# A change to a kernel

A Trainium2 kernel in raw Bass. Each change is traced through the code before it is run; then its result is given, and at the end why.

## The inputs

The reference program's inputs, by name, type and shape:

~~~text
x: float32 [4, 256, 256]
ctx_2048: float32 [4, 1601, 256]
pos_BxS2: int32 [4, 1601]
itok_BxS_4096_4607: int32 [4, 256]
mask_BxS2_bk0: bool [4, 1601]
L0_attn_qn_g: float32 [256]
L0_attn_qn_b: float32 [256]
L0_attn_kvn_g: float32 [256]
L0_attn_kvn_b: float32 [256]
L0_attn_Wq: float32 [256, 256]
L0_attn_bq: float32 [256]
L0_attn_Wkv: float32 [256, 512]
L0_attn_bkv: float32 [512]
L0_attn_Wo: float32 [256, 256]
L0_attn_bo: float32 [256]
L0_attn_ln_g: float32 [16]
L0_attn_ln_b: float32 [16]
L0_ffn_w_fc: float32 [1024, 256]
L0_ffn_w_proj: float32 [256, 1024]
L1_attn_norm_scale: float32 [256]
L1_attn_conv_w: float32 [256, 1, 4]
L1_attn_conv_b: float32 [256]
L1_attn_in_proj_w: float32 [768, 256]
L1_attn_dt_bias: float32 [256]
L1_attn_head_mix: float32 [16, 16]
L1_attn_out_proj_w: float32 [256, 256]
L1_xattn_Wq: float32 [2048, 256]
L1_xattn_Wk: float32 [512, 256]
L1_xattn_Wv: float32 [512, 256]
L1_xattn_Wo: float32 [256, 2048]
L1_xattn_q_norm_w: float32 [128]
L1_xattn_k_norm_w: float32 [128]
L1_ffn_w_gate: float32 [256, 8]
L1_ffn_wi_0: float32 [8, 256, 128]
L1_ffn_wi_1: float32 [8, 256, 128]
L1_ffn_wo: float32 [8, 128, 256]
~~~

## The kernel

This version passes the check below. Parts that the changes do not touch are left out, as marked.

~~~python
import math
from contextlib import ExitStack
import numpy as np
import concourse.bass as bass
from concourse import mybir
ALU = mybir.AluOpType
ACT = mybir.ActivationFunctionType
F32 = mybir.dt.float32
BF16 = mybir.dt.bfloat16
F16 = mybir.dt.float16
I32 = mybir.dt.int32
U32 = mybir.dt.uint32
U8 = mybir.dt.uint8
AX_X = mybir.AxisListType.X
P = 128
BATCH, SEQ, DM = 4, 256, 256
QT = SEQ // P
TILES = BATCH * QT
TOK = BATCH * SEQ
DC = DM // P
CTX = 1601
HEADS = 16
HD0 = DM // HEADS
FF = 4 * DM
FC = FF // P
MASKED = -1.0e30
class Stage:
# ... lines 28 to 36 left out
    def sb(self, name, shape, dt=F32):
        return self.ctx.enter_context(self.nc.sbuf_tensor(f"{self.name}_{name}", shape, dt))
    def banks(self):
        return self.ctx.enter_context(self.nc.psum_tensor(f"{self.name}_banks", [P, 8, 512], F32))
    def sem(self, name):
        s = self.ctx.enter_context(self.nc.semaphore(f"{self.name}_{name}"))
        self.numbers.append(s.num)
        return s
    def rewind(self):
# ... lines 46 to 51 left out
        for first, end in runs:
            self.nc.all_engine_barrier(sems_to_clear=range(first, end))
def chain(engine, sem):
    done = [0]
    def link(ins):
        done[0] += 1
        ins.then_inc(sem, 1)
        engine.wait_ge(sem, done[0])
    return link
def row_means(nc, link, stats, mean_var):
    for t in range(TILES):
        last = nc.vector.bn_aggr(mean_var[:, t, :], stats[:, t, :])
    link(last)
def bcast(ap, axis, n):
    shape = list(ap.shape)
    shape.insert(axis, n)
    return ap.unsqueeze(axis).to_broadcast(shape)
def self_attention(nc, x, const, a, w, kept):
    with Stage(nc, "self") as st:
        sb, sem = st.sb, st.sem
        ps = st.banks()
        PAD = 32
# ... lines 74 to 79 stand in the diff
        w_o = sb("w_o", [P, QT, GROUPS, DM])
# ... lines 81 to 86 stand in the diff
        causal = sb("causal", [P, SEQ])
        ones = sb("ones", [P, PAD + HD0])
        stats = const["stats"]
        mean_var = sb("mean_var", [P, TILES, 2])
        rs = sb("rs", [P, 4, TILES])
        size = sb("size", [P, 3, TILES])
        xn = sb("xn", [P, TILES, DM])
        qin_t = sb("qin_t", [P, DC, TOK])
        kvin_t = sb("kvin_t", [P, DC, TOK])
# ... lines 96 to 104 stand in the diff
        padded = sb("padded", [P, 2, 2 * HEADS, PAD])
        q_t = sb("q_t", [P, GROUPS, TOK])
        k_t = sb("k_t", [P, GROUPS, TOK])
        sm = sb("sm", [P, 3, 4, WIDE])
        mx = sb("mx", [P, 4, QT, 4])
        inv = sb("inv", [P, P])
# ... lines 111 to 119 stand in the diff
        places_loaded = sem("places_loaded")
        fc_loaded, fc_summed, fc_spread = sem("fc_loaded"), sem("fc_summed"), sem("fc_spread")
        dve_step, rs_ready, rs_done = sem("dve_step"), sem("rs_ready"), sem("rs_done")
# ... lines 123 to 128 stand in the diff
        scores_ready, mx_ready, lowered, probs_ready = sem("scores_ready"), sem("mx_ready"), sem("lowered"), sem("probs_ready")
        probs_t, pt_ready, pv_done, att_ready = sem("probs_t"), sem("pt_ready"), sem("pv_done"), sem("att_ready")
        out_ready, out_taken = sem("out_ready"), sem("out_taken")
        with nc.Block() as block:
            @block.sync
            def _(sp):
                sp.dma_start(x[:], w["x"].rearrange("b (t p) d -> p (b t) d", p=P)).then_inc(x_loaded, 16)
                sp.dma_start(ident[:], w["ident"]).then_inc(x_loaded, 16)
                for dst, src in (
# ... lines 138 to 141 left out
                    (w_qk[:, :, 0:DM], w["Wq"].rearrange("(c p) n -> p c n", p=P)),
                    (w_qk[:, :, DM:2 * DM], w["Wkv"][:, 0:DM].rearrange("(c p) n -> p c n", p=P)),
                    (w_v[:], w["Wkv"][:, DM:2 * DM].rearrange("(c p) n -> p c n", p=P)),
                    (b_qk[:, 0:DM], w["bq"].partition_broadcast(P)),
                    (b_qk[:, DM:2 * DM], w["bkv"][0:DM].partition_broadcast(P)),
                    (b_v[:], w["bkv"][DM:2 * DM].partition_broadcast(P)),
                    (wave[:, 0], w["cos"]),
                    (wave[:, 1], w["sin"]),
                ):
                    sp.dma_start(dst, src).then_inc(loaded, 16)
                sp.dma_start(causal[:], w["causal"]).then_inc(late_loaded, 16)
                sp.dma_start(b_o[:], w["bo"].partition_broadcast(P)).then_inc(late_loaded, 16)
                sp.dma_start(kept["where"][:], a["positions"][0]).then_inc(places_loaded, 16)
                sp.dma_start(kept["freq"][:], a["c_cross_freq"].partition_broadcast(P)).then_inc(places_loaded, 16)
                sp.dma_start(raw_fc.rearrange("p (c n) -> p c n", c=DC), w["fc"].rearrange("(c p) n -> p c n", p=P)).then_inc(fc_loaded, 16)
                sp.wait_ge(zeroed, 1)
                for j in range(4):
                    for n, col in enumerate(("ln_g", "ln_b")):
                        sp.dma_start(ln_cols[PAD * j:PAD * j + HD0, n:n + 1], w[col].rearrange("(d o) -> d o", o=1)).then_inc(cols_loaded, 16)
                for j in range(4):
                    for q in range(QT):
                        sp.dma_start(w_o[PAD * j + HD0 * q:PAD * j + HD0 * (q + 1), q],
                                     w["Wo"].rearrange("(g j d) n -> j d g n", j=4, d=HD0)[j]).then_inc(out_loaded, 16)
            @block.gpsimd
            def _(gp):
# ... lines 167 to 189 stand in the diff
                nc.vector.memset(half_pi[:], math.pi / 2)
                nc.vector.memset(ones[:, 0:HD0], 0.0)
                nc.vector.memset(ones[:, HD0:2 * HD0], 1.0)
                nc.vector.memset(ones[:, 2 * HD0:], 0.0)
                nc.vector.memset(all_ones[:], 1.0)
                link(nc.vector.memset(one_row[:], 0.0))
                nc.vector.memset(one_row[0:1], 1.0).then_inc(one_ready, 1)
                nc.vector.memset(padded[:], 0.0)
# ... lines 198 to 206 left out
                nc.vector.tensor_scalar(size[:, 1, :], size[:, 1, :], float(DM) * float(HD0) ** -0.5, None, ALU.mult).then_inc(size_ready, 1)
                ve.wait_ge(rs_done, 1)
                link(nc.vector.reciprocal(rs[:, 2, :], rs[:, 1, :]))
                for t in range(TILES):
                    nc.vector.tensor_scalar(xn[:, t, :], x[:, t, :], mean_var[:, t, 0:1], rs[:, 2, t:t + 1],
                                            ALU.subtract, ALU.mult).then_inc(xn_ready, 1)
                nc.vector.tensor_copy(ident_b[:], ident[:]).then_inc(ident_ready, 1)
                ve.wait_ge(loaded, 16 * 12)
                for b in range(BATCH):
                    ve.wait_ge(xt_ready, b + 1)
                    for c in range(DC):
# ... lines 218 to 258 stand in the diff
                link(nc.vector.reciprocal(fc_per[:], fc_per[:]))
                tern_fc = const["tern_fc"][:].rearrange("p c n -> p (c n)")
                nc.vector.tensor_scalar(below, raw_fc, fc_per[:, 0:1], -0.5, ALU.mult, ALU.is_lt)
                link(nc.vector.tensor_scalar(tern_fc, raw_fc, fc_per[:, 0:1], 0.5, ALU.mult, ALU.is_gt))
                nc.vector.tensor_tensor(tern_fc, tern_fc, below, ALU.subtract)
                def mask(u):
# ... lines 265 to 267 left out
                    for t in range(QT):
                        span = slice(t * P, t * P + (t + 1) * P)
                        for i in range(4):
                            last = nc.vector.tensor_tensor_reduce(sm[:, u % 3, i, span], ps[:, 4 + i, span], causal[:, SEQ - (t + 1) * P:SEQ],
                                                                  1.0, 3.0 * MASKED, ALU.add, ALU.max, mx[:, u % 4, t, i:i + 1])
                        last.then_inc(mx_ready, 1)
                def normalise(u):
                    b, g = divmod(u, GROUPS)
                    ve.wait_ge(pv_done, u + 1)
                    link(nc.vector.reciprocal(inv[:], ps[:, 3, P:2 * P]))
                    nc.vector.tensor_tensor(att[:, g, b * P:(b + 1) * P], ps[:, 3, 0:P], inv[:], ALU.mult).then_inc(att_ready, 1)
# ... lines 279 to 292 stand in the diff
                    if k >= 2 * GROUPS - 1 and k % GROUPS == GROUPS - 1:
                        add_out(k // GROUPS - 1)
                    if 0 <= k - 3 < UNITS_SELF:
                        normalise(k - 3)
            @block.scalar
            def _(ac):
# ... lines 299 to 304 left out
                for b in range(BATCH):
                    for t in range(QT * b, QT * (b + 1)):
                        last = nc.scalar.activation(turn[:, t], wave[:, :, t % QT, :], ACT.Identity, scale=size[:, 2, t:t + 1])
                        last.then_inc(turn_ready, 1)
                    ac.wait_ge(kvin_ready, b + 1)
                    for c in range(DC):
# ... lines 311 to 321 stand in the diff
                    ac.wait_ge(padded_t, t + 1)
                    bank = ps[:, 2 * (t % 2):2 * (t % 2) + 2, :].rearrange("p a (g n) -> p a g n", g=4)
                    if t == 0:
                        ac.wait_ge(cols_loaded, 16 * 8)
                    for n, turned in enumerate((q_t, k_t)):
                        last = nc.scalar.activation(turned[:, :, t * P:(t + 1) * P], bank[:, n], ACT.Identity, bias=ln_cols[:, 1:2],
                                                    scale=ln_cols[:, 0:1])
                    last.then_inc(qkt_ready, 1)
                def take_values(t):
                    ac.wait_ge(qkv_ready, t + 1)
                    nc.scalar.copy(v[:, HD0 + t * HEADS * PAD:HD0 + (t + 1) * HEADS * PAD].rearrange("p (h d) -> p h d", h=HEADS)[:, :, 0:HD0], ps[:, 6 + t % 2, 0:DM].rearrange("p (h d) -> p h d", h=HEADS)).then_inc(v_taken, 1)
                def spread_size():
# ... lines 334 to 352 stand in the diff
                    nc.scalar.activation(flat, flat, ACT.Exp, scale=float(HD0) ** -0.5).then_inc(probs_ready, 1)
                def copy_pt(u):
                    ac.wait_ge(probs_t, u + 1)
                    if u >= 2:
                        ac.wait_ge(pv_done, u - 1)
                    nc.scalar.copy(p_t[:, u % 2, :], ps[:, 0:3, :].rearrange("p a n -> p (a n)")).then_inc(pt_ready, 1)
# ... lines 359 to 364 left out
            def _(pe):
                for b in range(BATCH):
                    pe.wait_ge(xn_ready, 2 * b + 2)
# ... lines 368 to 370 left out
                                                       xn[:, b * QT + q, c * P:(c + 1) * P], ident[:])
                    last.then_inc(xt_ready, 1)
                def project(t):
                    pe.wait_ge(qin_ready, t // QT + 1)
                    pe.wait_ge(kvin_ready, t // QT + 1)
                    if t >= 2:
                        pe.wait_ge(qk_taken, t - 1)
                        pe.wait_ge(v_taken, t - 1)
                    tok = slice(t * P, (t + 1) * P)
# ... lines 380 to 391 stand in the diff
                    if t >= 2:
                        pe.wait_ge(qkt_ready, t - 1)
                    for g in range(8):
                        last = nc.tensor.transpose(ps[:, 2 * (t % 2) + g // 4, g % 4 * P:(g % 4 + 1) * P],
                                                   padded[:, t % 2, 4 * g:4 * g + 4, :].rearrange("p h d -> p (h d)"), ident[:])
                    last.then_inc(padded_t, 1)
                pe.wait_ge(loaded, 16 * 12)
# ... lines 399 to 410 stand in the diff
                    b, g = divmod(u, GROUPS)
                    if u >= 1:
                        pe.wait_ge(mx_ready, QT * u)
                    for t in range(QT):
                        for i in range(4):
                            rows = slice(PAD * i, PAD * (i + 1))
# ... lines 417 to 419 left out
                def turn_probs(u):
# ... lines 421 to 423 left out
                    for i in range(4):
                        for t in range(QT):
                            for c in range(t + 1):
                                to = i * SEQ + t * P if c == 0 else 4 * SEQ + i * P
                                last = nc.tensor.transpose(ps[:, to // 512, to % 512:to % 512 + P],
                                                           sm[:, u % 3, i, (t + c) * P:(t + c + 1) * P], ident[:])
                    last.then_inc(probs_t, 1)
                def weigh(u):
# ... lines 432 to 437 left out
                    for s in range(2):
                        for c, q in ((0, 0), (0, 1), (1, 1)):
                            for i in range(4):
                                at = i * SEQ + q * P if c == 0 else 4 * SEQ + i * P
                                room = HD0 * (1 - q)
                                if s == 0:
                                    room += PAD * (HEADS * (QT * b + c) + 4 * g + i)
                                weight = v[:, room:room + PAD] if s == 0 else ones[:, room:room + PAD]
                                last = nc.tensor.matmul(ps[PAD * i:PAD * (i + 1), 3, s * P:(s + 1) * P], weight, p_t[:, u % 2, at:at + P],
# ... lines 447 to 480 left out
def memory_attention(nc, x, const, a, w, kept):
    with Stage(nc, "memory") as st:
        sb, sem = st.sb, st.sem
        ps = st.banks()
# ... lines 485 to 503 left out
        p_t = [sb(f"p_t_{part}", [P, 2, 4, P], BF16) for part in ("hi", "lo")]
# ... lines 505 to 509 left out
        xn_ready, xt_ready, xnt_hi, xnt_lo = sem("xn_ready"), sem("xt_ready"), sem("xnt_hi"), sem("xnt_lo")
# ... lines 511 to 534 left out
        def turned_probs(t, g):
            n = TURNS * t + g
            if g < TURNS - 1:
                return ps[:, 4 + n % 2, :].rearrange("p (c n) -> p c n", c=4), slice(0, P), slice(0, 4)
            return ps[0:CTX_REST, 4 + n % 2, 0:P].unsqueeze(1), slice(0, CTX_REST), slice(0, 1)
        with nc.Block() as block:
            @block.sync
            def _(sp):
# ... lines 543 to 562 left out
                for row in range(BATCH):
                    sp.dma_start(flags[:, row], a["mask_BxS2_bk0"][row].partition_broadcast(P)).then_inc(mask_loaded, 16)
# ... lines 565 to 567 left out
                for gain, src in ((k_gain, "k_norm_w"), (q_gain, "q_norm_w")):
                    sp.dma_start(gain[:, 0, :], w[src].partition_broadcast(P)).then_inc(gains_loaded, 16)
                    sp.dma_start(gain[:, 1, 0:H2], w[src][H2:HD].partition_broadcast(P)).then_inc(gains_loaded, 16)
                    sp.dma_start(gain[:, 1, H2:HD], w[src][0:H2].partition_broadcast(P)).then_inc(gains_loaded, 16)
# ... lines 572 to 580 left out
            def _(gp):
# ... lines 582 to 587 left out
                def plain_rest(b):
# ... lines 589 to 591 left out
                    nc.gpsimd.tensor_tensor(ctx[1][:, b % 2], raw[:, b % 2], ctx[0][:, b % 2], ALU.subtract).then_inc(plain_lo, 1)
                bar(0)
                plain_rest(0)
                for b in range(1, BATCH):
# ... lines 596 to 599 left out
                    nc.gpsimd.tensor_tensor(ctx_t[1][:, b % 2], raw_t[:, b % 2], ctx_t[0][:, b % 2], ALU.subtract).then_inc(turned_lo, 1)
                    plain_rest(b)
            @block.vector
            def _(ve):
                link = chain(ve, dve_step)
# ... lines 605 to 608 left out
                for t in range(TILES):
                    nc.vector.tensor_scalar(xn[:, t, :], x[:, t, :], mean_var[:, t, 0:1], rs[:, 1, t:t + 1],
                                            ALU.subtract, ALU.mult).then_inc(xn_ready, 1)
                def lower_rows(b):
                    ve.wait_ge(xnt_hi, b + 1)
                    tok = slice(b * SEQ, (b + 1) * SEQ)
                    nc.vector.tensor_tensor(xn_t[1][:, :, tok], ps[:, 4 + b, :].rearrange("p (c n) -> p c n", c=DC), xn_t[0][:, :, tok],
                                            ALU.subtract).then_inc(xnt_lo, 1)
# ... lines 617 to 619 left out
                for i, (s, n) in enumerate(CHUNKS):
                    ve.wait_ge(turned_loaded[0], 16)
                    ve.wait_ge(first_hi, i + 1)
                    nc.vector.tensor_tensor(ctx_t[1][:, 0, :, s:s + n], raw_t[:, 0, :, s:s + n], ctx_t[0][:, 0, :, s:s + n],
                                            ALU.subtract).then_inc(first_lo, 1)
# ... lines 625 to 635 left out
                def rest(t, g):
# ... lines 637 to 639 left out
                    nc.vector.tensor_tensor(p_t[1][rows, n % 2, some, :], part, p_t[0][rows, n % 2, some, :], ALU.subtract).then_inc(pt_lo, 1)
# ... lines 641 to 650 left out
                def piece_rest(i):
                    ve.wait_ge(piece_hi, i + 1)
                    nc.vector.tensor_tensor(piece_part(i, 1), piece_raw(i), piece_part(i, 0), ALU.subtract).then_inc(piece_lo, 1)
# ... lines 654 to 675 left out
            def _(ac):
# ... lines 677 to 694 left out
                def high(t, g):
# ... lines 696 to 700 left out
                    nc.scalar.copy(p_t[0][rows, n % 2, some, :], part).then_inc(pt_hi, 1)
# ... lines 702 to 732 left out
            def _(pe):
                for b in range(BATCH):
                    pe.wait_ge(xn_ready, 2 * b + 2)
# ... lines 736 to 756 left out
                def turn(t, g):
# ... lines 758 to 794 left out
def ternary_ffn(nc, x, const, a):
    with Stage(nc, "ffn") as st:
        sb, sem = st.sb, st.sem
        ps = st.banks()
# ... lines 799 to 819 left out
        squares = sb("squares", [P, 2, FF], BF16)
# ... lines 821 to 835 left out
        squared, hvar_ready, hvar_done = sem("squared"), sem("hvar_ready"), sem("hvar_done")
        h_clipped, h_t, hhi_ready, hlo_ready = sem("h_clipped"), sem("h_t"), sem("hhi_ready"), sem("hlo_ready")
        down_ready, added = sem("down_ready"), sem("added")
        with nc.Block() as block:
# ... lines 840 to 843 left out
            def _(gp):
# ... lines 845 to 847 left out
                def centre(t):
                    gp.wait_ge(h_ready, t + 1)
                    nc.gpsimd.tensor_scalar(hmean[:, t:t + 1], hsum[:, t:t + 1], -1.0 / FF, None, ALU.mult).then_inc(mean_ready, 1)
                def deviate(t):
                    gp.wait_ge(hvar_ready, t + 1)
                    nc.gpsimd.tensor_tensor(hvar[:, 1, t:t + 1], hvar[:, 0, t:t + 1], half[:, 0:1], ALU.pow).then_inc(hvar_done, 1)
# ... lines 854 to 859 left out
            def _(ve):
# ... lines 861 to 865 left out
                def lower_rows(b):
                    ve.wait_ge(hi_ready, b + 1)
                    tok = slice(b * SEQ, (b + 1) * SEQ)
                    nc.vector.tensor_tensor(rows_lo[:, :, tok], ps[:, 4 + b, :].rearrange("p (c n) -> p c n", c=DC),
                                            rows_hi[:, :, tok], ALU.subtract).then_inc(lo_ready, 1)
# ... lines 871 to 889 left out
                nc.vector.tensor_scalar(mean_size[:], ps[:, 2, 0:1], 1.0 / (FF * DM), None, ALU.mult).then_inc(size_taken, 1)
# ... lines 891 to 898 left out
                nc.vector.tensor_tensor(flat, flat, below[:], ALU.subtract).then_inc(proj_ready, 1)
# ... lines 900 to 907 left out
                def vary(t):
                    ve.wait_ge(squared, t + 1)
                    nc.vector.tensor_scalar(hvar[:, 0, t:t + 1], hsq[:, t:t + 1], 1.0 / FF, 1e-6, ALU.mult, ALU.add).then_inc(hvar_ready, 1)
                def h_rest(t):
                    ve.wait_ge(hhi_ready, t + 1)
                    nc.vector.tensor_tensor(h_lo[:, t % 2], ps[:, 4:6, :].rearrange("p a (c n) -> p (a c) n", n=P),
                                            h_hi[:, t % 2], ALU.subtract).then_inc(hlo_ready, 1)
# ... lines 915 to 937 left out
            def _(ac):
# ... lines 939 to 946 left out
                def gelu(t):
                    ac.wait_ge(up_ready, t + 1)
                    if t >= 2:
                        ac.wait_ge(squared, t - 1)
# ... lines 951 to 953 left out
                def centre(t):
                    ac.wait_ge(mean_ready, t + 1)
                    if t >= 3:
                        ac.wait_ge(h_t, t - 2)
                    nc.scalar.activation(off[:, t % 3, :], h[:, t % 2, :], ACT.Identity, bias=hmean[:, t:t + 1]).then_inc(off_ready, 1)
                def square(t):
                    if t >= 2:
                        ac.wait_ge(squared, t - 1)
                    nc.scalar.activation(squares[:, t % 2, :], h[:, t % 2, :], ACT.Square, bias=hmean[:, t:t + 1],
                                         accum_out=hsq[:, t:t + 1]).then_inc(squared, 1)
# ... lines 964 to 986 left out
            def _(pe):
# ... lines 988 to 1005 left out
                def turn(t):
# ... lines 1007 to 1044 left out
def gated_scan(nc, x, const, a, w, kept, first_row):
    with Stage(nc, "scan") as st:
        sb, sem = st.sb, st.sem
        ps = st.banks()
# ... lines 1049 to 1087 left out
        v_taken, swap_taken, v_turned, gate_ready = sem("v_taken"), sem("swap_taken"), sem("v_turned"), sem("gate_ready")
# ... lines 1089 to 1091 left out
        xn_ready, normed_added = sem("xn_ready"), sem("normed_added")
# ... lines 1093 to 1101 left out
        def first(ap):
# ... lines 1103 to 1105 left out
        with nc.Block() as block:
            @block.sync
            def _(sp):
# ... lines 1109 to 1114 left out
                ):
                    sp.dma_start(dst, src).then_inc(loaded, 16)
                sp.dma_start(ctx_t[:], a["ctx_t"][0].rearrange("(c p) n -> p c n", p=P)).then_inc(ctx_loaded, 16)
            @block.gpsimd
            def _(gp):
# ... lines 1120 to 1124 left out
                nc.gpsimd.memset(first(keep_row[:])[:, :, 0:1], 0.0).then_inc(masks_ready, 1)
# ... lines 1126 to 1138 left out
                gp.wait_ge(xn_ready, TILES)
# ... lines 1140 to 1150 left out
            def _(ve):
# ... lines 1152 to 1157 left out
                for t in range(TILES):
                    nc.vector.tensor_scalar(xr[:, t, :], x[:, t, :], mean_var[:, t, 0:1], rs[:, 1, t:t + 1],
                                            ALU.subtract, ALU.mult).then_inc(xr_ready, 1)
# ... lines 1161 to 1179 left out
                for t in range(TILES):
                    nc.vector.tensor_scalar(xn[:, t, :], x[:, t, :], mean_var[:, t, 0:1], rs[:, 3, t:t + 1],
                                            ALU.subtract, ALU.mult).then_inc(xn_ready, 1)
# ... lines 1183 to 1187 left out
                def take_v(c):
                    wait_projected(c, "v")
                    nc.vector.tensor_tensor(by_row(v_in[:, c, :]), by_row(projected(c, "v")), bcast(cos[:], 1, BATCH), ALU.mult).then_inc(v_taken, 1)
# ... lines 1191 to 1195 left out
                def fall(c):
# ... lines 1197 to 1200 left out
                    nc.vector.tensor_tensor(chunks(since[:, c, :]), chunks(decay[:, c, :]),
                                            chunks(decay[:, c, :])[:, :, 0:1].to_broadcast([P, RUNS, CHUNK]),
                                            ALU.subtract).then_inc(since_ready, 1)
# ... lines 1204 to 1254 left out
            def _(ac):
# ... lines 1256 to 1268 left out
                for h in range(2):
                    for c in range(DC):
                        rows = slice(PAIR_ROWS * h, PAIR_ROWS * (h + 1))
                        ac.wait_ge(conv_done, DC * h + c + 1)
                        nc.scalar.activation(xs[:, c, h * 512:(h + 1) * 512], acc[:, c, rows].rearrange("p b n -> p (b n)"), ACT.Silu,
                                             bias=conv_b[:, c:c + 1]).then_inc(xs_ready, 1)
# ... lines 1275 to 1279 left out
                for c in range(DC):
                    ac.wait_ge(dt_exp, c + 1)
                    nc.scalar.activation(dt[:, c, :], dt[:, c, :], ACT.Ln, bias=1.0).then_inc(dt_ln, 1)
# ... lines 1283 to 1298 left out
            def _(pe):
# ... lines 1300 to 1306 left out
                def project(j, n):
                    c, name = PROJECTED[j]
                    wt, col = {"dt": (w_in, 0), "v": (w_in, DM), "swap": (w_swap, 0), "gate": (w_in, 2 * DM)}[name]
# ... lines 1310 to 1326 left out
                pe.wait_ge(v_taken, 2)
# ... lines 1328 to 1349 left out
QH, KVH, HD = 16, 4, 128
# ... lines 1351 to 1364 left out
STEPS = KT
# ... lines 1366 to 1387 left out
def pass_at(slot, late):
    h, rest = divmod(slot - late, STEPS)
# ... lines 1390 to 1400 left out
def ctx_span(chunk):
    first = max(4 * chunk - QT, 0)
    return slice(first * P, min((4 * chunk + 4 - QT) * P, CTX))
def half_tables(engine, tab, gain, cos, sin, s):
    cols, n = slice(s * H2, (s + 1) * H2), cos.shape[1]
# ... lines 1406 to 1408 left out
def count_turns(link, engine, angle, turns, where_f, where, freq):
    wide = list(angle.shape)
# ... lines 1411 to 1420 left out
def cross_attention(nc, x, const, a, w, kept, first_row, experts):
    with Stage(nc, "cross") as keep:
        sb = keep.sb
# ... lines 1424 to 1434 left out
        with Stage(nc, "cross_w") as st:
            ps = st.banks()
            row = st.sb("row", [P, TILES, DM])
# ... lines 1438 to 1442 left out
            with nc.Block() as block:
# ... lines 1444 to 1466 left out
                def _(ve):
# ... lines 1468 to 1472 left out
                    for t in range(TILES):
                        nc.vector.tensor_scalar(row[:, t, :], x[:, t, :], mean_var[:, t, 0:1], rs[:, 2, t:t + 1],
                                                ALU.subtract, ALU.mult).then_inc(row_ready, 1)
# ... lines 1476 to 1482 left out
def cross_stream(nc, x, const, a, w, experts, w_q, w_kv, w_o, k_gain, q_gain, freq, ones, less, half, eps, own_t, in_t, ctx_t,
                 where, where_f, angle, turns, sin, k_tab, q_tab, raw):
    with Stage(nc, "stream") as st:
        sb, sem = st.sb, st.sem
        ps = st.banks()
# ... lines 1488 to 1492 left out
        squares = sb("squares", [P, 4, HD], BF16)
        by_cos = sb("by_cos", [P, 2, 4, HD])
        by_sin = sb("by_sin", [P, 2, 4, HD])
# ... lines 1496 to 1512 left out
        projected, squared, v_taken, taken = sem("projected"), sem("squared"), sem("v_taken"), sem("taken")
# ... lines 1514 to 1521 left out
        where_loaded, pool_step, turns_ready, angle_step, angle_ready = (sem(s) for s in ("where_loaded", "pool_step", "turns_ready", "angle_step", "angle_ready"))
# ... lines 1523 to 1575 left out
        def turned_heads(u):
# ... lines 1577 to 1591 left out
        with nc.Block() as block:
# ... lines 1593 to 1623 left out
            def _(pe):
# ... lines 1625 to 1665 left out
                def turn(u):
                    pe.wait_ge(normed_ready, u + 1)
                    wait_bank6("turn", u)
# ... lines 1669 to 1697 left out
                def weigh(step):
# ... lines 1699 to 1701 left out
                    if n == 0 and t == 0:
                        pe.wait_ge(v_taken, 2 * NCH * (g + 1))
# ... lines 1704 to 1754 left out
            def _(ac):
# ... lines 1756 to 1769 left out
                def square(u, n):
                    ac.wait_ge(projected, part_at[(u, n)] + 1)
                    if part_at[(u, n)] >= 1:
                        ac.wait_ge(squared, part_at[(u, n)])
                    if u >= 2:
                        ac.wait_ge(var_ready, u - 1)
                    heads, some = projected_heads(u, n), part_tiles(u, n)
                    for h in range(some.start, some.stop):
                        last = nc.scalar.activation(squares[:, h, :], heads[:, h - some.start, :], ACT.Square, accum_out=ss[:, u % 2, h:h + 1])
                    last.then_inc(squared, 1)
                def vary(u, n):
                    heads = slice(0, width(u))
                    if u >= 2:
                        ac.wait_ge(rms_ready, u - 1)
                    ac.wait_ge(squared, part_at[(u, n)] + 1)
                    nc.scalar.activation(var[:, u % 2, heads], ss[:, u % 2, heads], ACT.Identity, bias=eps[:, 0:1],
                                         scale=1.0 / HD).then_inc(var_ready, 1)
                def take_values(u, n):
                    g, i, chunk = unit(u)
                    tiles = tiles_of(chunk)[part_tiles(u, n)]
                    if g >= 2:
                        ac.wait_ge(weighed, STEPS * (HALVES * (g - 2) + 1) + tiles.stop)
                    nc.scalar.copy(v[:, g % 2, tiles.start:tiles.stop, :], projected_values(u, n)).then_inc(v_taken, 1)
                def high(u):
# ... lines 1794 to 1800 left out
                    nc.scalar.copy(place(0, u), turned_heads(u)).then_inc(hi_ready, 1)
# ... lines 1802 to 1845 left out
            def _(gp):
# ... lines 1847 to 1879 left out
                for slot in SLOTS:
# ... lines 1881 to 1886 left out
                    for b in range(1, BATCH):
                        at = slot - last_use(b, 0) + 36
                        if at == 0:
# ... lines 1890 to 1893 left out
                            nc.gpsimd.tensor_tensor(angle[:], bcast(where_f[:], 2, H2), bcast(freq[:], 1, KT), ALU.mult).then_inc(turns_ready, 1)
# ... lines 1895 to 1907 left out
            def _(ve):
# ... lines 1909 to 1928 left out
                def accumulate_rest(step):
# ... lines 1930 to 1934 left out
                    rest = acc[:, (h + 1) % 2, :]
                    if t == REST + 1:
                        ve.wait_ge(sum_ready, h)
                        nc.vector.tensor_tensor(rest, room(step - 1), room(step), ALU.add).then_inc(rest_ready, 1)
                    else:
                        ve.wait_ge(rest_ready, t - REST - 1)
                        nc.vector.tensor_tensor(rest[0:r], rest[0:r], room(step)[0:r], ALU.add).then_inc(rest_ready, 1)
                def take_top(h):
                    ve.wait_ge(most_turned, h + 1)
                    nc.vector.tensor_reduce(top[:], turned_most.rearrange("p (c n) -> p c n", c=4), AX_X, ALU.max).then_inc(top_ready, 1)
                def place_top(h):
# ... lines 1946 to 1948 left out
                    nc.vector.tensor_tensor(tops[:], bcast(const["ident_b"][:], 1, 4), bcast(top[:], 2, P), ALU.mult).then_inc(tops_ready, 1)
                def rotate(u, n):
                    g, i, chunk = unit(u)
                    b, k = divmod(g, KVH)
                    heads, some = projected_heads(u, n), part_tiles(u, n)
                    if k == 0 and b >= 1:
                        if i < QT:
                            ve.wait_ge(q_tab_ready, 2 * b)
                        else:
                            ve.wait_ge(k_tab_ready, 2 * (NCH * (b - 1) + chunk + 1))
                    ve.wait_ge(squared, part_at[(u, n)] + 1)
                    if i >= QT:
                        ve.wait_ge(v_taken, keys_at[(u, n)] + 1)
                    if u >= 2:
                        ve.wait_ge(normed_ready, u - 1)
                    if i < QT:
                        tab = [bcast(f[:, i, :], 1, REP) for f in q_tab]
                    else:
                        tiles = tiles_of(chunk)[some]
                        tab = [f[:, tiles.start:tiles.stop, :] for f in k_tab]
                    nc.vector.tensor_tensor(by_cos[:, u % 2, some], heads, tab[0], ALU.mult)
                    nc.vector.tensor_tensor(by_sin[:, u % 2, some], heads, tab[1], ALU.mult).then_inc(taken, 1)
                def low(u):
                    ve.wait_ge(hi_ready, u + 1)
                    nc.vector.tensor_tensor(place(1, u), turned_heads(u), place(0, u), ALU.subtract).then_inc(lo_ready, 1)
                def att_low(h):
                    ve.wait_ge(att_hi, h + 1)
                    nc.vector.tensor_tensor(att[1][:], ps[:, 2 + h % HALVES, :].rearrange("p (h q) -> p h q", h=PAIR), att[0][:],
                                            ALU.subtract).then_inc(att_lo, 1)
                def invert(h):
                    n = h % HALVES
                    ve.wait_ge(sum_ready, h + 1)
                    nc.vector.reciprocal(inv[:, 4 * n:4 * n + 4], ps[:, 6, 0:4]).then_inc(inv_ready, 1)
                    ve.wait_ge(inv_ready, h + 1)
# ... lines 1983 to 1997 left out
                for slot in SLOTS:
# ... lines 1999 to 2022 left out
                    if g == GROUPS - 1 and late in (12, 15, 18):
                        some = slice(512 * (late // 3 - 4), 512 * (late // 3 - 3))
                        ve.wait_ge(pair_hi, 1)
                        nc.vector.tensor_tensor(in_t[1][:].rearrange("p c n -> p (c n)")[:, some], spare[:, some],
                                                in_t[0][:].rearrange("p c n -> p (c n)")[:, some], ALU.subtract).then_inc(pair_lo, 1)
# ... lines 2028 to 2050 left out
def expert_ffn(nc, x, const, a, w, first_row, out):
    with Stage(nc, "moe") as st:
        sb, sem = st.sb, st.sem
        ps = st.banks()
# ... lines 2055 to 2078 left out
        first = [first_pair(tile[:]) for tile in first_row["in_t"]]
# ... lines 2080 to 2088 left out
        xn_ready, xt_ready, xnt_ready, xnt_lo = sem("xn_ready"), sem("xt_ready"), sem("xnt_ready"), sem("xnt_lo")
# ... lines 2090 to 2365 left out
~~~

## The check

Each version is built for the chip and then run in the instruction-level simulator with its race detector on. The run must end, and the outputs must be finite and agree with the reference within bounds. A version can fail by a data race, a semaphore race, a deadlock, NaN or inf, wrong values, a read of memory that it has not written, or a refusal by the build. The simulator fills memory that was never written with NaN and refuses most reads of bytes that still belong to an earlier tile. The race detector takes semaphore waits and drains, with what follows from them, as order. Queue order serves between TensorE's matmuls and transposes, except in the row-tile case below; on another engine it does not order a compute instruction's write after an earlier compute instruction's read, whatever the distance. It also counts as data races, when nothing orders them, two engines on one PSUM bank and 32-partition quadrant, reads included; two matmuls from different row tiles of one tiling mode into one bank and quadrant; and two Pool instructions in which different Q7 cores both read or both write the same 16 partitions, the cores being counted from each operand's start partition. A wait on an engine's compute instruction covers its earlier compute instructions. Most reads of SBUF or PSUM bytes last written under another tensor's name are refused, padding included.

## Change 1, to the kernel above

~~~diff
--- before.py
+++ after.py
@@ -74,6 +74,8 @@
         GROUPS = HEADS // 4
         UNITS_SELF = BATCH * GROUPS
         WIDE = P + SEQ
+        PLAIN_BIAS = 3
+        PAD_BEHIND = 5
         ident, ident_b, half_pi = const["ident"], const["ident_b"], const["half_pi"]
         w_qk = sb("w_qk", [P, DC, 2 * DM])
         w_v = sb("w_v", [P, DC, DM])
@@ -81,6 +83,8 @@
         b_qk = sb("b_qk", [P, 2 * DM])
         b_v = sb("b_v", [P, DM])
         b_o = sb("b_o", [P, DM])
+        b_rows = sb("b_rows", [P, 3 * DM], BF16)
+        picks = sb("picks", [P, P], BF16)
         gains = sb("gains", [P, 4, DC])
         ln_cols = sb("ln_cols", [P, 2])
         wave = sb("wave", [P, 2, QT, HD0 // 2])
@@ -96,9 +100,8 @@
         one_row = sb("one_row", [P, P])
         v = sb("v", [P, HD0 + TILES * HEADS * PAD])
         turn = sb("turn", [P, TILES, 2, HD0 // 2])
-        by_cos = sb("by_cos", [P, 2 * HEADS, HD0 // 2, 2])
-        by_sin = sb("by_sin", [P, 2 * HEADS, HD0 // 2, 2])
-        rot = sb("rot", [P, 2, 2 * HEADS, HD0])
+        by_cos = sb("by_cos", [P, 2, 2 * HEADS, HD0 // 2, 2])
+        by_sin = sb("by_sin", [P, 2, 2 * HEADS, HD0 // 2, 2])
         squares = sb("squares", [P, 2 * HEADS, HD0])
         hstat = sb("hstat", [P, 2, 4, 2 * HEADS])
         hinv = sb("hinv", [P, 2, 2 * HEADS])
@@ -111,9 +114,13 @@
         p_t = sb("p_t", [P, 2, 4 * WIDE])
         att = sb("att", [P, GROUPS, BATCH * P])
         x_loaded, loaded, late_loaded, out_loaded = sem("x_loaded"), sem("weights_loaded"), sem("causal_loaded"), sem("out_weights_loaded")
+        pool_step, bias_rows = sem("pool_step"), sem("bias_rows")
         bias_added, zeroed, ident_ready = sem("bias_added"), sem("zeroed"), sem("ident_ready")
-        raw_fc = sm[:].rearrange("p u i n -> p (u i n)")[:, 0:DC * FF]
+        flat_sm = sm[:].rearrange("p u i n -> p (u i n)")
+        raw_fc = flat_sm[:, 0:DC * FF]
+        rot = flat_sm[:, DC * FF:DC * FF + 3 * 2 * DM].rearrange("p (s h d) -> p s h d", s=3, h=2 * HEADS)
         below = p_t[:].rearrange("p u n -> p (u n)")[:, 0:DC * FF]
+        rest = p_t[:].rearrange("p u n -> p (u n)")[:, DC * FF:DC * FF + 3 * DM]
         all_ones = sb("all_ones", [P, P])
         fc_size = sb("fc_size", [P, 1])
         fc_per = sb("fc_per", [P, 1])
@@ -123,6 +130,7 @@
         size_ready, size_done, turn_ready = sem("size_ready"), sem("size_done"), sem("turn_ready")
         xn_ready, xt_ready, qin_ready, kvin_ready = sem("xn_ready"), sem("xt_ready"), sem("qin_ready"), sem("kvin_ready")
         qkv_ready, qk_taken, v_taken, one_ready = sem("qkv_ready"), sem("qk_taken"), sem("v_taken"), sem("one_ready")
+        waved, turned_heads = sem("waved"), sem("turned_heads")
         rot_ready, squared, hvar_ready, hrs_done, hinv_ready = sem("rot_ready"), sem("squared"), sem("hvar_ready"), sem("hrs_done"), sem("hinv_ready")
         cols_loaded = sem("cols_loaded")
         padded_ready, padded_t, qkt_ready = sem("padded_ready"), sem("padded_t"), sem("qkt_ready")
@@ -167,23 +175,51 @@
                 nc.gpsimd.memset(ln_cols[:], 0.0)
                 nc.gpsimd.memset(w_o[:], 0.0).then_inc(zeroed, 1)
                 nc.gpsimd.memset(v[:], 0.0).then_inc(zeroed, 1)
+                link = chain(gp, pool_step)
+                nc.gpsimd.memset(b_rows[:], 0.0)
+                link(nc.gpsimd.memset(picks[:], 0.0))
+                for row in (0, 32, 64):
+                    link(nc.gpsimd.memset(picks[row:row + 1], 1.0))
                 gp.wait_ge(loaded, 16 * 12)
-                for t in range(TILES):
+                first = squares[:].rearrange("p h d -> p (h d)").bitcast(BF16)[:, 0:3 * DM]
+                for cols, bias in ((slice(0, 2 * DM), b_qk), (slice(2 * DM, 3 * DM), b_v)):
+                    link(nc.gpsimd.tensor_copy(b_rows[0:1, cols], bias[0:1]))
+                    last = nc.gpsimd.tensor_copy(first[:, cols], bias[:])
+                    link(last)
+                for cols, bias in ((slice(0, 2 * DM), b_qk), (slice(2 * DM, 3 * DM), b_v)):
+                    last = nc.gpsimd.tensor_tensor(rest[:, cols], bias[:], first[:, cols], ALU.subtract)
+                link(last)
+                link(nc.gpsimd.tensor_copy(b_rows[32:33], rest[32:33]))
+                link(nc.gpsimd.tensor_copy(first[:], rest[:]))
+                nc.gpsimd.tensor_tensor(b_rows[64:65], rest[64:65], first[64:65], ALU.subtract).then_inc(bias_rows, 1)
+                gp.wait_ge(bias_rows, 1)
+                def turn_pairs(t):
+                    gp.wait_ge(waved, t + 1)
+                    rot_v = rot[:, t % 3].rearrange("p h (d e) -> p h d e", e=2)
+                    nc.gpsimd.tensor_tensor(rot_v[:, :, :, 0], by_cos[:, t % 2, :, :, 0], by_sin[:, t % 2, :, :, 1], ALU.subtract)
+                    nc.gpsimd.tensor_tensor(rot_v[:, :, :, 1], by_cos[:, t % 2, :, :, 1], by_sin[:, t % 2, :, :, 0],
+                                            ALU.add).then_inc(turned_heads, 1)
+                def pad(t):
                     gp.wait_ge(rot_ready, t + 1)
                     gp.wait_ge(hinv_ready, t + 1)
                     if t >= 2:
                         gp.wait_ge(padded_t, t - 1)
-                    nc.gpsimd.tensor_tensor(padded[:, t % 2, :, 0:HD0], rot[:, t % 2], bcast(hinv[:, t % 2, :], 2, HD0),
+                    nc.gpsimd.tensor_tensor(padded[:, t % 2, :, 0:HD0], rot[:, t % 3], bcast(hinv[:, t % 2, :], 2, HD0),
                                             ALU.mult).then_inc(padded_ready, 1)
-                    if t == 0:
-                        gp.wait_ge(late_loaded, 32)
-                        gp.wait_ge(xn_ready, TILES)
-                    nc.gpsimd.tensor_tensor(x[:, t, :], x[:, t, :], b_o[:], ALU.add).then_inc(bias_added, 1)
+                for k in range(TILES + 2):
+                    if k < TILES:
+                        turn_pairs(k)
+                    if k >= 2:
+                        pad(k - 2)
+                gp.wait_ge(late_loaded, 32)
+                gp.wait_ge(xn_ready, TILES)
                 for u in range(UNITS_SELF):
                     for t in range(QT):
                         part = sm[:, u % 3, :, t * P:t * P + (t + 1) * P]
                         gp.wait_ge(mx_ready, QT * u + t + 1)
                         nc.gpsimd.tensor_tensor(part, part, bcast(mx[:, u % 4, t, :], 2, (t + 1) * P), ALU.subtract).then_inc(lowered, 1)
+                    if u < TILES:
+                        nc.gpsimd.tensor_tensor(x[:, u, :], x[:, u, :], b_o[:], ALU.add).then_inc(bias_added, 1)
             @block.vector
             def _(ve):
                 link = chain(ve, dve_step)
@@ -218,41 +254,40 @@
                         last = nc.vector.tensor_scalar(kvin_t[:, c, b * SEQ:(b + 1) * SEQ], ps[:, b, c * SEQ:(c + 1) * SEQ],
                                                        gains[:, 2, c:c + 1], gains[:, 3, c:c + 1], ALU.mult, ALU.add)
                     last.then_inc(kvin_ready, 1)
-                def wave_of(t, n):
-                    if n == 0:
-                        ve.wait_ge(turn_ready, t + 1)
-                        ve.wait_ge(qkv_ready, t + 1)
+                def wave_of(t):
+                    ve.wait_ge(turn_ready, t + 1)
+                    ve.wait_ge(qkv_ready, t + 1)
+                    if t >= 2:
+                        ve.wait_ge(turned_heads, t - 1)
                     qk_v = ps[:, 4 + t % 2, :].rearrange("p (h d e) -> p h d e", h=2 * HEADS, e=2)
                     wide = [P, 2 * HEADS, HD0 // 2, 2]
-                    return nc.vector.tensor_tensor((by_cos, by_sin)[n][:], qk_v, turn[:, t, n, :].unsqueeze(1).unsqueeze(3).to_broadcast(wide),
-                                                   ALU.mult)
-                def rotate(t):
-                    if t >= 2:
-                        ve.wait_ge(padded_ready, t - 1)
-                    rot_v = rot[:, t % 2].rearrange("p h (d e) -> p h d e", e=2)
-                    nc.vector.tensor_tensor(rot_v[:, :, :, 0], by_cos[:, :, :, 0], by_sin[:, :, :, 1], ALU.subtract)
-                    link(nc.vector.tensor_tensor(rot_v[:, :, :, 1], by_cos[:, :, :, 1], by_sin[:, :, :, 0], ALU.add))
-                    link(nc.vector.tensor_reduce(hstat[:, t % 2, 0, :], rot[:, t % 2], AX_X, ALU.add))
-                    nc.vector.scalar_tensor_tensor(rot[:, t % 2], bcast(hstat[:, t % 2, 0, :], 2, HD0), -1.0 / HD0, rot[:, t % 2],
+                    for n, waves_of in enumerate((by_cos, by_sin)):
+                        last = nc.vector.tensor_tensor(waves_of[:, t % 2], qk_v, turn[:, t, n, :].unsqueeze(1).unsqueeze(3).to_broadcast(wide),
+                                                       ALU.mult)
+                    last.then_inc(waved, 1)
+                def centre(t):
+                    ve.wait_ge(turned_heads, t + 1)
+                    link(nc.vector.tensor_reduce(hstat[:, t % 2, 0, :], rot[:, t % 3], AX_X, ALU.add))
+                    nc.vector.scalar_tensor_tensor(rot[:, t % 3], bcast(hstat[:, t % 2, 0, :], 2, HD0), -1.0 / HD0, rot[:, t % 3],
                                                    ALU.mult, ALU.add).then_inc(rot_ready, 1)
                 def vary(t):
                     ve.wait_ge(squared, t + 1)
-                    link(nc.vector.tensor_reduce(hstat[:, t % 2, 0, :], squares[:], AX_X, ALU.add))
-                    nc.vector.tensor_scalar(hstat[:, t % 2, 2, :], hstat[:, t % 2, 0, :], 1.0 / HD0, 1e-5, ALU.mult, ALU.add).then_inc(hvar_ready, 1)
+                    link(nc.vector.tensor_reduce(hstat[:, t % 2, 1, :], squares[:], AX_X, ALU.add))
+                    nc.vector.tensor_scalar(hstat[:, t % 2, 2, :], hstat[:, t % 2, 1, :], 1.0 / HD0, 1e-5, ALU.mult, ALU.add).then_inc(hvar_ready, 1)
                 def invert(t):
                     ve.wait_ge(hrs_done, t + 1)
                     if t >= 2:
                         ve.wait_ge(padded_ready, t - 1)
                     nc.vector.reciprocal(hinv[:, t % 2, :], hstat[:, t % 2, 3, :]).then_inc(hinv_ready, 1)
-                for t in range(TILES):
-                    wave_of(t, 0)
-                    if t >= 1:
-                        invert(t - 1)
-                    wave_of(t, 1).then_inc(qk_taken, 1)
-                    ve.wait_ge(qk_taken, t + 1)
-                    rotate(t)
-                    vary(t)
-                invert(TILES - 1)
+                for k in range(TILES + 2):
+                    if k < TILES:
+                        wave_of(k)
+                    if k >= 2:
+                        vary(k - 2)
+                    if 0 <= k - 1 < TILES:
+                        centre(k - 1)
+                    if k >= 2:
+                        invert(k - 2)
                 ve.wait_ge(places_loaded, 32)
                 ve.wait_ge(fc_spread, 1)
                 link(nc.vector.tensor_scalar(fc_per[:], const["fc_mean"][:], 1e-6, None, ALU.add))
@@ -279,14 +314,14 @@
                     ve.wait_ge(att_ready, u + 1)
                 def add_out(b):
                     ve.wait_ge(out_ready, b + 1)
-                    if b == 0:
-                        ve.wait_ge(bias_added, TILES)
+                    ve.wait_ge(bias_added, QT * (b + 1))
                     nc.vector.tensor_tensor(x[:, QT * b:QT * (b + 1), :], x[:, QT * b:QT * (b + 1), :],
                                             ps[:, 3, :].rearrange("p (t n) -> p t n", t=QT), ALU.add).then_inc(out_taken, 1)
                     ve.wait_ge(out_taken, b + 1)
                     for t in range(QT * b, QT * (b + 1)):
                         nc.vector.bn_stats(stats[:, t, :], x[:, t, :])
                 ve.wait_ge(late_loaded, 32)
+                ve.wait_ge(padded_ready, TILES)
                 for k in range(UNITS_SELF + GROUPS):
                     if k < UNITS_SELF:
                         mask(k)
@@ -311,11 +346,14 @@
                         last = nc.scalar.activation(qin_t[:, c, b * SEQ:(b + 1) * SEQ], ps[:, b, c * SEQ:(c + 1) * SEQ],
                                                     ACT.Identity, bias=gains[:, 1, c:c + 1], scale=gains[:, 0, c:c + 1])
                     last.then_inc(qin_ready, 1)
+                def square(t):
+                    ac.wait_ge(rot_ready, t + 1)
+                    if t == 0:
+                        ac.wait_ge(bias_rows, 1)
+                    else:
+                        ac.wait_ge(hvar_ready, t)
+                    nc.scalar.activation(squares[:], rot[:, t % 3], ACT.Square).then_inc(squared, 1)
                 def deviate(t):
-                    ac.wait_ge(rot_ready, t + 1)
-                    if t >= 1:
-                        ac.wait_ge(hvar_ready, t)
-                    nc.scalar.activation(squares[:], rot[:, t % 2], ACT.Square).then_inc(squared, 1)
                     ac.wait_ge(hvar_ready, t + 1)
                     nc.scalar.activation(hstat[:, t % 2, 3, :], hstat[:, t % 2, 2, :], ACT.Sqrt).then_inc(hrs_done, 1)
                 def copy_turned(t):
@@ -334,19 +372,21 @@
                     ac.wait_ge(qkv_ready, 5)
                     nc.scalar.activation(const["fc_mean"][:], ps[:, 6, DM:DM + 1], ACT.Identity, scale=1.0 / (FF * DM)).then_inc(fc_spread, 1)
                 ac.wait_ge(zeroed, 2)
-                take_values(0)
-                deviate(0)
-                for t in range(TILES):
-                    if t + 1 == 4:
-                        spread_size()
-                    if t + 1 < TILES:
-                        take_values(t + 1)
-                        deviate(t + 1)
-                    if t == 0:
+                for k in range(TILES + 4):
+                    if k < TILES:
+                        take_values(k)
+                    if k == 2:
                         ac.wait_ge(fc_loaded, 16)
                         nc.scalar.activation(below, raw_fc, ACT.Abs,
                                              accum_out=fc_size[:]).then_inc(fc_summed, 1)
-                    copy_turned(t)
+                    if k == 5:
+                        spread_size()
+                    if 0 <= k - 2 < TILES:
+                        deviate(k - 2)
+                    if 0 <= k - 1 < TILES:
+                        square(k - 1)
+                    if 0 <= k - 4 < TILES:
+                        copy_turned(k - 4)
                 def exponent(u):
                     ac.wait_ge(lowered, QT * (u + 1))
                     flat = sm[:, u % 3].rearrange("p i n -> p (i n)")
@@ -380,12 +420,17 @@
                     if t == 4:
                         pe.wait_ge(fc_summed, 1)
                         nc.tensor.matmul(ps[:, 6, DM:DM + 1], all_ones[:], fc_size[:], start=True, stop=True)
-                    for dst, src, wt, bias in ((ps[:, 4 + t % 2, 0:DM], qin_t, w_qk[:, :, 0:DM], b_qk[:, 0:DM]),
-                                               (ps[:, 4 + t % 2, DM:2 * DM], kvin_t, w_qk[:, :, DM:2 * DM], b_qk[:, DM:2 * DM]),
-                                               (ps[:, 6 + t % 2, 0:DM], kvin_t, w_v, b_v[:])):
+                    if t == PLAIN_BIAS:
+                        pe.wait_ge(bias_rows, 1)
+                    for n, (dst, src, wt, bias) in enumerate(((ps[:, 4 + t % 2, 0:DM], qin_t, w_qk[:, :, 0:DM], b_qk[:, 0:DM]),
+                                                              (ps[:, 4 + t % 2, DM:2 * DM], kvin_t, w_qk[:, :, DM:2 * DM], b_qk[:, DM:2 * DM]),
+                                                              (ps[:, 6 + t % 2, 0:DM], kvin_t, w_v, b_v[:]))):
                         for c in range(DC):
                             nc.tensor.matmul(dst, src[:, c, tok], wt[:, c, :], start=(c == 0), stop=False)
-                        last = nc.tensor.matmul(dst, one_row[:], bias, start=False, stop=True)
+                        if t < PLAIN_BIAS:
+                            last = nc.tensor.matmul(dst, one_row[:], bias, start=False, stop=True)
+                        else:
+                            last = nc.tensor.matmul(dst, picks[:], b_rows[:, n * DM:(n + 1) * DM], start=False, stop=True)
                     last.then_inc(qkv_ready, 1)
                 def turn_heads(t):
                     pe.wait_ge(padded_ready, t + 1)
@@ -399,12 +444,12 @@
                 pe.wait_ge(one_ready, 1)
                 for t in range(TILES):
                     project(t)
-                    if t == 2:
+                    if t == PAD_BEHIND:
                         pe.wait_ge(qin_ready, BATCH)
-                    if t >= 2:
-                        turn_heads(t - 2)
-                turn_heads(TILES - 2)
-                turn_heads(TILES - 1)
+                    if t >= PAD_BEHIND:
+                        turn_heads(t - PAD_BEHIND)
+                for t in range(TILES - PAD_BEHIND, TILES):
+                    turn_heads(t)
                 pe.wait_ge(qkt_ready, TILES)
                 pe.wait_ge(v_taken, TILES)
                 def score(u):
~~~

### Trace

1. The hunks, in order.
- Constants PLAIN_BIAS = 3 and PAD_BEHIND = 5.
- New tensors b_rows [P, 768] BF16 and picks [P, P] BF16.
- by_cos and by_sin gain two slots. The tensor rot goes.
- New semaphores pool_step, bias_rows, waved, turned_heads. rot becomes columns 2048 to 3583 of sm, in three slots. rest is columns 2048 to 2815 of p_t.
- Pool: builds picks and three bias rows, using squares as BF16 scratch; runs turn_pairs and pad in a skewed loop; moves the b_o add into the unit loop.
- DVE: wave_of does both products and increments waved. rotate becomes centre. The loop is skewed, and `wave_of(t, 1).then_inc(qk_taken, 1)` with its wait is removed.
- DVE: add_out waits bias_added per batch; a wait `padded_ready, TILES` stands before the masks.
- ACT: square is split from deviate, and the loop runs k from 0 to 11.
- PE: project uses picks and b_rows from t = 3; turn_heads trails by five.

2. Space and ranges. b_rows adds 1536 bytes, picks 256, by_cos and by_sin 4096 together, and rot gives back 2 * 512 * 4 = 4096. Net growth is 1792 bytes per partition; the total cannot be formed from the printed lines. sm has 3 * 4 * 384 = 4608 columns and rot ends at 3584. p_t has 3072 and rest ends at 2816. squares holds 512 fp32, which is 1024 BF16 elements, and first takes 768. All fit.

3. Are the Pool bias instructions ordered among different Q7 cores? The Trainium skill's GPSIMD page says that consecutive Pool instructions are no barrier between cores. `link(nc.gpsimd.memset(picks[:], 0.0))` waits for both memsets. Each one-row memset at 0, 32 and 64 is linked. The copies into b_rows[0:1] and first are linked, the two subtractions into rest are full height with the second linked, and the copy to b_rows[32:33] and the copy to first are linked. The last subtraction is followed by `gp.wait_ge(bias_rows, 1)`. Every partial-partition access has a wait on each side.

4. Is the bias value right? Row 0 holds bf16(bias) and row 32 holds bf16(bias - first). first is then overwritten with bf16(rest), so row 64 holds rest minus that. picks has ones in rows 0, 32 and 64 and zeros elsewhere, and b_rows is zero elsewhere. The product adds the three parts to every token. Both operands are BF16, the output is fp32 PSUM, and start=False continues the group. PE waits bias_rows at t = 3. ACT overwrites squares only after `ac.wait_ge(bias_rows, 1)` in square(0).

5. What goes with the removed DVE block? Old loop: `wave_of(t, 1).then_inc(qk_taken, 1)` and `ve.wait_ge(qk_taken, t + 1)`, plus `ve.wait_ge(padded_ready, t - 1)` in rotate. The new wave_of ends in `last.then_inc(waved, 1)`. No printed line of the new version increments qk_taken. Who still waits for it?

6. project, on lines outside every hunk and therefore unchanged, reads `if t >= 2: pe.wait_ge(qk_taken, t - 1)`. For t = 2 the value asked for is 1. Could an omitted line supply it? Lines left out are unchanged from the passing version, in which the DVE wait `qk_taken, t + 1` counted exactly one increment per tile from the removed line. An additional increment elsewhere would have broken that count as an order, so no hidden source is indicated. qk_taken stays at 0.

7. The first trips, engine by engine.
- PE: project(0) and project(1) have no such wait; qkv_ready reaches 2. project(2) stops on qk_taken >= 1.
- DVE: k = 0 runs wave_of(0), waved 1. k = 1 runs wave_of(1), waved 2, then centre(0) after turned_heads 1, so rot_ready is 1. k = 2 runs wave_of(2), which waits `qkv_ready, 3` and stops.
- Pool: turn_pairs(0) and turn_pairs(1) finish; turn_pairs(2) waits waved >= 3 and stops.
- ACT: take_values(0), take_values(1), square(0); then take_values(2) waits qkv_ready >= 3 and stops.
No engine left running increments qk_taken. The sync queue only issues DMAs. This is a hang on every schedule.

8. Can a race be met before the hang? Tiles 0 and 1 use banks 4 and 6, then 5 and 7. DVE reads banks 4 and 5 and ACT reads 6 and 7 only after qkv_ready 1 and 2. Pool writes rot slots 0 and 1 after waved; centre(0) reads after turned_heads 1, and its link orders the in-place write. square(0) reads rot slot 0 after rot_ready 1. rot's columns are disjoint from raw_fc, which the DMA fills at 0 to 2047. Nothing unordered is reached.

9. A later place: pad(k - 3) on Pool reads rot[(k - 3) % 3], and turn_pairs(k) writes the same slot one iteration later. For k = 3, pad(0) reads slot 0, then turn_pairs(3) writes it after only `gp.wait_ge(waved, 4)`. wave_of(3) follows turned_heads 2 and qkv_ready 4, and neither comes after padded_ready 1. Queue order does not order a Pool write after a read, so this would be a race. It needs waved = 4, which the hang in step 7 prevents.

10. The remaining places. mask(1) overwrites rot's columns only after `ve.wait_ge(padded_ready, TILES)`. add_out(b) waits bias_added 2(b + 1), and the Pool adds one per unit for u = 0 to 7, giving 8 in all; add_out(3) needs 8. Those counts agree. by_cos slot reuse is closed by `ve.wait_ge(turned_heads, t - 1)`.

11. Weighing. The missing increment of qk_taken is certain and is met at the third tile. The rot reuse in step 9 lies behind it and cannot be executed. The forecast is that PE waits for ever in project(2), with DVE, Pool and ACT stalled behind it: a deadlock.

Verdict before the run: it deadlocks (chance of passing: 2 in 100).

### Result

The version deadlocked.

~~~text
DeadlockException: Deadlock detected!
simulate(): machine quiescent with 11 timeline(s) still parked — deadlock:
  Core 0: PE is stuck at I-949 (EventSemaphore, just before kernel.py:429): self_qk_taken (Sem124) is 0 and must be >= 1. Nothing found on this core adds to it under that name.
  Core 0: DVE is stuck at I-325 (EventSemaphore, just before kernel.py:265): self_qkv_ready (Sem123) is 2 and must be >= 3. PE I-958 (Matmult, kernel.py:431) would add 1, but comes 9 instructions after I-949, where PE is stuck; 5 more instructions would add to it.
  Core 0: SP is stuck at I-1941 (EventSemaphore, just after kernel.py:171): barrier_Pool_Activation_PE_DVE_SP_release (Sem97) is 0 and must be >= 1. PL I-1944 (EventSemaphore, just before kernel.py:53) would add 4, but comes 72 instructions after I-127, where PL is stuck; 15 more instructions would add to it.
  Core 0: ACT is stuck at I-745 (TensorCopy, kernel.py:370): self_qkv_ready (Sem123) is 2 and must be >= 3. PE I-958 (Matmult, kernel.py:431) would add 1, but comes 9 instructions after I-949, where PE is stuck; 5 more instructions would add to it.
  Core 0: PL is stuck at I-127 (
~~~

## Trying a fix

Steps 5 and 6 found it: PE I-949 needs self_qk_taken (Sem124) >= 1; DVE I-325 and ACT I-745 wait behind it; PL's entry is cut. project must await waved. Step 9's rot reuse needs padded_ready; bank 6's late spread_size must again precede take_values(4), whose v_taken releases project(6).

~~~diff
--- before.py
+++ after.py
@@ -196,4 +196,6 @@
                 def turn_pairs(t):
                     gp.wait_ge(waved, t + 1)
+                    if t >= 3:
+                        gp.wait_ge(padded_ready, t - 2)
                     rot_v = rot[:, t % 3].rearrange("p h (d e) -> p h d e", e=2)
                     nc.gpsimd.tensor_tensor(rot_v[:, :, :, 0], by_cos[:, t % 2, :, :, 0], by_sin[:, t % 2, :, :, 1], ALU.subtract)
@@ -374,4 +376,6 @@
                 ac.wait_ge(zeroed, 2)
                 for k in range(TILES + 4):
+                    if k == 4:
+                        spread_size()
                     if k < TILES:
                         take_values(k)
@@ -380,6 +384,4 @@
                         nc.scalar.activation(below, raw_fc, ACT.Abs,
                                              accum_out=fc_size[:]).then_inc(fc_summed, 1)
-                    if k == 5:
-                        spread_size()
                     if 0 <= k - 2 < TILES:
                         deviate(k - 2)
@@ -415,5 +417,5 @@
                     pe.wait_ge(kvin_ready, t // QT + 1)
                     if t >= 2:
-                        pe.wait_ge(qk_taken, t - 1)
+                        pe.wait_ge(waved, t - 1)
                         pe.wait_ge(v_taken, t - 1)
                     tok = slice(t * P, (t + 1) * P)
~~~

waved t - 1 covers both products of wave_of(t - 2), so project may reuse its bank. padded_ready t - 2 counts pad(t - 3), which Pool issued one trip earlier, so no cycle arises. spread_size needs project(4), which needs only v_taken 3 and fc_summed, both reached by then. Tracing the skewed loops to tile 7 finds no circular wait. No space is added. The remaining risk is a fault in a left-out line that the hang hid. Chance of passing: 82 in 100.

The patched version passed the check.

The run confirms that the patched version ends and passes; it was not run on a chip. The patch cures the hang and keeps the change, except that `spread_size()` moves back to k == 4. The rot and bank 6 edits were not tested alone, so no run shows that either is needed; the case for them rests on the code. "needs only v_taken 3 and fc_summed" is false: `project(4)` also waits for waved 3, qin_ready 3 and kvin_ready 3. `qk_taken` stays declared, unused.

## Why change 1 failed

The deciding rule comes from the code and the message: a wait needs an increment of its own semaphore. Before the change, `wave_of(t, 1).then_inc(qk_taken, 1)` supplied it and kept PE off a bank that DVE was still reading. A chip would hang too, since the Trainium skill's page on debugging hangs names unsatisfiable semaphore waits as a cause.

The trace in hindsight. The forecast before the first run was right, by the right cause. Steps 5 and 6 decided it. Step 6 inferred from the old count that omitted lines hold no other increment, which the message bears out.

Step 7 is false in "The sync queue only issues DMAs": that queue also has `sp.wait_ge(zeroed, 1)`, and the message shows SP parked at the barrier release.

Step 9's second fault holds by the code. The hang hid it, so it was not run. The patched version does not have it: `gp.wait_ge(padded_ready, t - 2)` asks for 1 at t = 3, which `pad(0)` supplies.

Step 10 calls its list "The remaining places", and step 11 sees only the rot reuse behind the hang, but both miss a third fault. Change 1 puts `spread_size()` at k == 5, after `take_values(4)`, and of ACT's work on bank 6 `project(6)` awaits only v_taken 5, which `take_values(4)` supplies. PE could then write bank 6 while ACT reads `ps[:, 6, DM:DM + 1]` in it, which the check counts as a data race. The hang hid this too, so it was not run; in the patched version v_taken 5 comes after that read.

To carry over. When a rewrite of one engine's loop deletes or renames a `then_inc`, search every engine for waits on the old semaphore, including lines outside the diff, and work out the first value asked for. When it moves a buffer's writer to another engine, check that the write is ordered after the last read of the slot that it reuses. When it reorders two reads of one PSUM bank, check that the wait of the bank's next writer still covers the later read.
